# A change to a kernel

A Trainium2 kernel in Tile for eight cores. Each change is traced through the code before it is run; then its result is given, and at the end why.

## The inputs

From the reference program:

~~~python
kernel_name = 'mk_adj_resnorm_d2_adj_r2_957858'
~~~

The reference program's inputs, by name, type and shape, before any split over the cores:

~~~text
x: bfloat16 [16, 512, 512]
adj: bfloat16 [16, 512, 512]
L0_gnn_router_w: bfloat16 [512, 4]
L0_gnn_router_b: bfloat16 [4]
L0_gnn_expert_w: bfloat16 [4, 512, 512]
L0_gnn_bn_gamma: bfloat16 [4, 512]
L0_gnn_bn_beta: bfloat16 [4, 512]
L1_gnn_Wq: bfloat16 [512, 512]
L1_gnn_Wk: bfloat16 [512, 512]
L1_gnn_Wv: bfloat16 [512, 512]
L1_gnn_Wo: bfloat16 [512, 512]
~~~

## The kernel

This version passes the check below.

~~~python
import contextlib
from collections import deque
import numpy as np
import concourse.bass as bass
from concourse import mybir
from concourse.kernels.custom_comms.operand import get_peer_info
from concourse.libnrt import ArmIdentity
F32 = mybir.dt.float32
BF16 = mybir.dt.bfloat16
I32 = mybir.dt.int32
AF = mybir.ActivationFunctionType
ALU = mybir.AluOpType
AX = mybir.AxisListType
PE = mybir.EngineType.PE
POOL = mybir.EngineType.Pool
ACT = mybir.EngineType.Activation
DVE = mybir.EngineType.DVE
SP = mybir.EngineType.SP
NB = 2
N = 512
D = 512
T = 4
NE = 4
NH = 16
HD = 32
BN_EPS = 1e-5
LN_EPS = 1e-5
GROUPS = [list(range(8))]
def input_shard_spec():
    return {
        "x": (("core_a", "core_b", "hbm"), None, None),
        "adj": (("core_a", "core_b", "hbm"), None, None),
    }
def kernel(tc, ins, outs):
    nc = tc.nc
    x, adj, out = ins["x"], ins["adj"], outs[0]
    pid = nc.sync.partition_id()
    ident_np = np.eye(128, dtype=np.float32)
    sel_np = np.zeros((128, 16), np.float32)
    for p in range(128):
        sel_np[p, p % 8] = 1.0
    sel_np[0:8, 8] = 1.0
    sel_np[8:16, 9] = 1.0
    sel_np[:, 10:14] = np.arange(4)[None, :]
    ident_d = nc.inline_tensor(ident_np, "ident_f32")
    sel_d = nc.inline_tensor(sel_np, "sel_f32")
    pa_of = {}
    for k in range(128):
        a = ArmIdentity(k, n=128)
        pa_of[a.logical] = a.pa
    with contextlib.ExitStack() as st:
        cp = st.enter_context(tc.sbuf_pool(name="const", bufs=1))
        wp = st.enter_context(tc.sbuf_pool(name="work", bufs=1))
        pp = st.enter_context(tc.sbuf_pool(name="probs", bufs=2))
        sp = st.enter_context(tc.sbuf_pool(name="small", bufs=2))
        ps = st.enter_context(tc.psum_pool(name="ps", bufs=5))
        po = st.enter_context(tc.psum_pool(name="po", bufs=2))
        pf = st.enter_context(tc.psum_pool(name="pf", bufs=1))
        def bank(dt=F32):
            return ps.tile([128, 512 if dt == F32 else 1024], dt, name="s", tag="s")
        def olbank(dt=F32):
            return po.tile([128, 512 if dt == F32 else 1024], dt, name="ol", tag="ol")
        def fbank():
            return pf.tile([128, 512], F32, name="f", tag="f")
        st.enter_context(tc.manual_schedule(engines={PE, ACT, DVE, SP}))
        nc.scalar.preload_act_table_set("natural_log_exp_and_others")
        xn = [wp.tile([128, T, D], BF16, name=f"xn{b}", tag=f"A{b}") for b in range(NB)]
        an = [wp.tile([128, T, N], BF16, name=f"an{b}", tag=f"B{b}") for b in range(NB)]
        identf = cp.tile([128, 128], F32, name="identf")
        self32 = cp.tile([128, 16], F32, name="self32")
        rwb = cp.tile([128, T, NE], BF16, name="rwb")
        rbb = cp.tile([128, NE], BF16, name="rbb")
        gb = cp.tile([32, 128], BF16, name="gb")
        wraw = {}
        def load_w(w):
            wraw[w] = wp.tile([128, T, D], BF16, name=f"raw{w}", tag=f"R{w}")
            nc.sync.dma_start(out=wraw[w][:], in_=ins[f"L1_gnn_{w}"][:, :].rearrange("(t p) h -> p t h", p=128))
        nc.scalar.dma_start(out=identf[:], in_=ident_d[:, :])
        for b in range(NB):
            xv = x[b].rearrange("(t p) d -> p t d", p=128)
            av_ = adj[b].rearrange("(t p) m -> p t m", p=128)
            if b == 0:
                for i in range(2):
                    nc.sync.dma_start(out=xn[b][:, 2 * i : 2 * i + 2, :], in_=xv[:, 2 * i : 2 * i + 2, :])
                for i in range(2):
                    nc.sync.dma_start(out=an[b][:, 2 * i : 2 * i + 2, :], in_=av_[:, 2 * i : 2 * i + 2, :])
            else:
                nc.sync.dma_start(out=xn[b][:], in_=xv)
                nc.sync.dma_start(out=an[b][:], in_=av_)
        for w in ("Wq", "Wk"):
            load_w(w)
        nc.scalar.dma_start(out=rwb[:], in_=ins["L0_gnn_router_w"][:, :].rearrange("(t p) e -> p t e", p=128))
        nc.scalar.dma_start(out=rbb[:], in_=ins["L0_gnn_router_b"][:].partition_broadcast(128))
        nc.gpsimd.dma_start(out=self32[:], in_=sel_d[:, :])
        nc.gpsimd.dma_start(out=gb[0:16, :], in_=ins["L0_gnn_bn_gamma"][:, :].rearrange("e (t k) -> (e t) k", k=128))
        nc.gpsimd.dma_start(out=gb[16:32, :], in_=ins["L0_gnn_bn_beta"][:, :].rearrange("e (t k) -> (e t) k", k=128))
        warm = cp.tile([128, 512], BF16, name="warm")
        nc.vector.memset(warm[:], 0.0)
        def warm_pe(n):
            w = olbank()
            for _ in range(n):
                nc.tensor.matmul(w[:], lhsT=warm[:, 0:128], rhs=warm[:], start=True, stop=True)
        warm_pe(9)
        ones_f = cp.tile([128, 128], F32, name="ones_f")
        nc.vector.memset(ones_f[:], 1.0)
        ones32 = cp.tile([128, 32], BF16, name="ones32")
        nc.vector.memset(ones32[:], 1.0)
        eps = cp.tile([128, 1], F32, name="eps")
        nc.vector.memset(eps[:], LN_EPS)
        identb = cp.tile([128, 128], BF16, name="identb")
        nc.vector.tensor_copy(identb[:], identf[:])
        rwf = cp.tile([128, T, NE], F32, name="rwf")
        nc.vector.tensor_copy(rwf[:], rwb[:])
        def rsqrt_eps(dst, src):
            nc.scalar.activation(dst, src, AF.Ln, bias=eps[:])
            nc.scalar.activation(dst, dst, AF.Exp, scale=-0.5)
        xT = [wp.tile([128, T, N], BF16, name=f"xT{b}", tag=f"X{b}") for b in range(NB)]
        aT = [wp.tile([128, T, N], BF16, name=f"aT{b}", tag=f"D{b}") for b in range(NB)]
        eT = [wp.tile([128, T, N], BF16, name=f"eT{b}") for b in range(NB)]
        oT = [wp.tile([128, T, N], F32, name=f"oT{b}", tag=f"Z{b}") for b in range(NB)]
        tT = [wp.tile([128, T, N], BF16, name=f"tT{b}", tag=f"F{b}") for b in range(NB)]
        wsel = [wp.tile([128, T, D], BF16, name=f"wsel{b}", tag=f"C{b}") for b in range(NB)]
        ST = cp.tile([128, NB, T, 2], F32, name="ST")
        xs = cp.tile([128, NB, T], F32, name="xs")
        sc = cp.tile([1, NB, NE], F32, name="sc")
        oh1 = cp.tile([1, NB, NE], F32, name="oh1")
        oh = cp.tile([128, NB, NE], F32, name="oh")
        idx = cp.tile([1, NB], I32, name="idx")
        iota = self32[:, 10:14]
        def transpose4(src, outs_, t_outer):
            order = [(t, h) for t in range(T) for h in range(T)] if t_outer else [(t, h) for h in range(T) for t in range(T)]
            for t, h in order:
                nc.tensor.transpose(
                    outs_[h][:, t * 128 : (t + 1) * 128], src[:, t, h * 128 : (h + 1) * 128], identb[:]
                )
        def x_transpose(b):
            tps = [bank(BF16) for _ in range(T)]
            transpose4(xn[b], tps, b == 0)
            for h in range(T):
                nc.scalar.activation(xT[b][:, h, :], tps[h][:, 0:512], AF.Copy, accum_out=xs[:, b, h : h + 1])
        def adj_transpose(b):
            tps = [bank(BF16), olbank(BF16), olbank(BF16), bank(BF16)]
            transpose4(an[b], tps, b == 0)
            for m in range(T):
                nc.vector.tensor_copy(aT[b][:, m, :], tps[m][:, 0:512])
        def route(b):
            spm = fbank()
            for h in range(T):
                nc.tensor.matmul(
                    spm[0:1, 0:NE], lhsT=xs[:, b, h : h + 1], rhs=rwf[:, h, :], start=h == 0, stop=h == T - 1,
                )
            nc.vector.scalar_tensor_tensor(
                sc[:, b, :], spm[0:1, 0:NE], 1.0 / N, rbb[0:1, :], op0=ALU.mult, op1=ALU.add
            )
            mx = sp.tile([1, 1], F32, name="mx")
            nc.vector.tensor_reduce(mx[:], sc[:, b, :], axis=AX.X, op=ALU.max)
            pen = sp.tile([1, NE], F32, name="pen")
            nc.vector.tensor_scalar(pen[:], sc[:, b, :], mx[:], 4.0, op0=ALU.is_lt, op1=ALU.mult)
            nc.vector.tensor_tensor(pen[:], pen[:], iota[0:1, :], op=ALU.add)
            mi = sp.tile([1, 1], F32, name="mi")
            nc.vector.tensor_reduce(mi[:], pen[:], axis=AX.X, op=ALU.min)
            nc.vector.tensor_scalar_min(mi[:], mi[:], 3.0)
            nc.vector.tensor_copy(idx[:, b : b + 1], mi[:])
            nc.vector.tensor_scalar(oh1[:, b, :], iota[0:1, :], mi[:], None, op0=ALU.is_equal)
            ev = nc.sync.value_load(idx[0:1, b : b + 1], min_val=0, max_val=NE - 1)
            nc.sync.dma_start(
                out=wsel[b][:],
                in_=ins["L0_gnn_expert_w"][bass.ds(ev, 1), :, :].rearrange("e (t p) k -> p (e t) k", p=128),
            )
        def agg(b, extra_dve=None):
            for h in range(T):
                tps = bank()
                for m in range(T):
                    nc.tensor.matmul(
                        tps[:], lhsT=xn[b][:, m, h * 128 : (h + 1) * 128], rhs=aT[b][:, m, :],
                        start=m == 0, stop=m == T - 1,
                    )
                nc.vector.tensor_copy(tT[b][:, h, :], tps[:])
                if extra_dve:
                    extra_dve(h)
        def expert(b, extra_act=None, extra_dve=None):
            for k in range(T):
                ops = bank()
                for h in range(T):
                    nc.tensor.matmul(
                        ops[:], lhsT=wsel[b][:, h, k * 128 : (k + 1) * 128], rhs=tT[b][:, h, :],
                        start=h == 0, stop=h == T - 1,
                    )
                nc.scalar.activation(oT[b][:, k, :], ops[:], AF.Copy)
                bs = sp.tile([128, 6], F32, name="bs")
                nc.vector.bn_stats(bs[:], ops[:])
                nc.vector.bn_aggr(ST[:, b, k, :], bs[:])
                if extra_act:
                    extra_act(k)
                if extra_dve:
                    extra_dve(k)
        rsw = {w: cp.tile([128, T], F32, name=f"rs{w}") for w in ("Wq", "Wk", "Wv")}
        def row_mean(w, t):
            junk = sp.tile([128, D], BF16, name="junk")
            nc.scalar.activation(junk[:], wraw[w][:, t, :], AF.Copy, scale=1.0 / D, accum_out=rsw[w][:, t : t + 1])
        def center(w, t):
            nc.vector.tensor_scalar(wraw[w][:, t, :], wraw[w][:, t, :], rsw[w][:, t : t + 1], None, op0=ALU.subtract)
        x_transpose(0)
        adj_transpose(0)
        route(0)
        for t in range(T):
            row_mean("Wq", t)
        agg(0)
        x_transpose(1)
        adj_transpose(1)
        route(1)
        for w in ("Wv", "Wo"):
            load_w(w)
        ohp = fbank()
        nc.tensor.matmul(
            ohp[:, 0 : NB * NE], lhsT=ones_f[0:1, :], rhs=oh1[:].rearrange("p b e -> p (b e)"), start=True, stop=True
        )
        nc.vector.tensor_copy(oh[:].rearrange("p b e -> p (b e)"), ohp[:, 0 : NB * NE])
        ohs = cp.tile([16, NE], F32, name="ohs")
        nc.vector.tensor_scalar(ohs[:], oh[0:16, 0, :], self32[0:16, 8:9], None, op0=ALU.mult)
        nc.vector.scalar_tensor_tensor(ohs[:], oh[0:16, 1, :], self32[0:16, 9:10], ohs[:], op0=ALU.mult, op1=ALU.add)
        oha = cp.tile([128, NE], F32, name="oha")
        with tc.collective(replica_groups=GROUPS, shared_outs=[oha[:]], sems=1) as cc:
            (recv,) = cc.sems
            inc = cc.remote_dma_broadcast_einops(oha[:], ohs[:], remote_sem=recv, repeat="R p f -> S (R p) f")
            cc.wait_inc(recv, inc, acquire=[oha[:]])
        expert(0, extra_act=lambda k: row_mean("Wk", k))
        for t in range(T):
            row_mean("Wv", t)
        nc.scalar.activation(eT[0][:, 0:2], aT[0][:, 0:2], AF.Exp, scale=2.0)
        agg(1, extra_dve=lambda h: center("Wq", h))
        match = cp.tile([128, NB], F32, name="match")
        mtmp = cp.tile([128, NB, NE], F32, name="mtmp")
        nc.vector.tensor_tensor(
            mtmp[:], oh[:], oha[:].unsqueeze(1).to_broadcast([128, NB, NE]), op=ALU.mult
        )
        nc.vector.tensor_reduce(match[:], mtmp[:], axis=AX.X, op=ALU.add)
        expert(1, extra_dve=lambda k: center("Wk", k) if k < 3 else None)
        wT = {w: wp.tile([128, T, D], BF16, name=f"wT{w}") for w in ("Wq", "Wk", "Wv", "Wo")}
        def transpose_w(w, act=(1, 3), tiles=range(T)):
            for h in tiles:
                tp = bank(BF16)
                for t in range(T):
                    nc.tensor.transpose(tp[:, t * 128 : (t + 1) * 128], wraw[w][:, t, h * 128 : (h + 1) * 128], identb[:])
                if h in act:
                    nc.scalar.activation(wT[w][:, h, :], tp[:, 0:512], AF.Copy)
                else:
                    nc.vector.tensor_copy(wT[w][:, h, :], tp[:, 0:512])
        transpose_w("Wo", act=range(T))
        cps = olbank()
        nc.tensor.matmul(cps[:, 0:NB], lhsT=ones_f[:], rhs=match[:], start=True, stop=True)
        gps = olbank(BF16)
        nc.tensor.transpose(gps[:, 0:32], gb[:], identb[0:32, 0:32])
        transpose_w("Wq", act=(0, 1), tiles=range(2))
        nc.scalar.activation(eT[0][:, 2:4], aT[0][:, 2:4], AF.Exp, scale=2.0)
        nc.scalar.activation(eT[1][:, 2:4], aT[1][:, 2:4], AF.Exp, scale=2.0)
        sq = cp.tile([128, NB, T], F32, name="sq")
        nc.vector.tensor_tensor(sq[:], ST[:, :, :, 0], ST[:, :, :, 0], op=ALU.mult)
        nc.vector.tensor_tensor(ST[:, :, :, 1], ST[:, :, :, 1], sq[:], op=ALU.add)
        sps = fbank()
        nc.tensor.transpose(sps[0:16, 0:128], ST[:].rearrange("p b t s -> p (b t s)"), identf[:])
        stm = cp.tile([16, 128], F32, name="stm")
        nc.vector.tensor_copy(stm[:], sps[0:16, 0:128])
        sta = cp.tile([128, 128], F32, name="sta")
        with tc.collective(replica_groups=GROUPS, shared_outs=[sta[:]], sems=1) as cc:
            (recv,) = cc.sems
            inc = cc.remote_dma_broadcast_einops(sta[:], stm[:], remote_sem=recv, repeat="R p f -> S (R p) f")
            cc.wait_inc(recv, inc, acquire=[sta[:]])
        cnt = cp.tile([128, NB], F32, name="cnt")
        rcnt = cp.tile([128, NB], F32, name="rcnt")
        nc.vector.tensor_scalar(cnt[:], cps[:, 0:NB], 0.125, 1.0 / N, op0=ALU.mult, op1=ALU.max)
        nc.vector.reciprocal(rcnt[:], cnt[:])
        nc.vector.tensor_tensor(match[:], match[:], rcnt[:], op=ALU.mult)
        selm = cp.tile([128, NB, 8], F32, name="selm")
        nc.vector.tensor_tensor(
            selm[:], match[:].unsqueeze(2).to_broadcast([128, NB, 8]),
            self32[:, 0:8].unsqueeze(1).to_broadcast([128, NB, 8]), op=ALU.mult,
        )
        gbT = cp.tile([128, 2, NE, T], F32, name="gbT")
        nc.vector.tensor_copy(gbT[:], gps[:, 0:32].rearrange("p (a e t) -> p a e t", a=2, e=NE))
        gsel = cp.tile([128, 2, NB, T], F32, name="gsel")
        for b in range(NB):
            gtmp = sp.tile([128, 2, T, NE], F32, name="gtmp")
            nc.vector.tensor_tensor(
                gtmp[:],
                gbT[:].rearrange("p a e t -> p a t e"),
                oh[:, b, :].unsqueeze(1).unsqueeze(1).to_broadcast([128, 2, T, NE]),
                op=ALU.mult,
            )
            nc.vector.tensor_reduce(gsel[:, :, b, :], gtmp[:], axis=AX.X, op=ALU.add)
        center("Wk", 3)
        for t in range(T):
            center("Wv", t)
        transpose_w("Wq", tiles=(2, 3))
        transpose_w("Wk")
        transpose_w("Wv")
        warm_pe(2)
        pst = fbank()
        nc.tensor.matmul(pst[:, 0:16], lhsT=sta[:], rhs=selm[:].rearrange("p b c -> p (b c)"), start=True, stop=True)
        mv = pst[:, 0:16].rearrange("p (b t s) -> p b t s", b=NB, s=2)
        m2 = cp.tile([128, NB, T], F32, name="m2")
        mean = cp.tile([128, NB, T], F32, name="mean")
        nc.vector.tensor_copy(mean[:], mv[:, :, :, 0])
        nc.vector.tensor_tensor(m2[:], mean[:], mean[:], op=ALU.mult)
        nc.vector.tensor_tensor(m2[:], mv[:, :, :, 1], m2[:], op=ALU.subtract)
        av = cp.tile([128, NB, T], F32, name="av")
        bv = cp.tile([128, NB, T], F32, name="bv")
        rsqrt_eps(av[:], m2[:])
        nc.vector.tensor_tensor(av[:], av[:], gsel[:, 0], op=ALU.mult)
        nc.vector.tensor_tensor(bv[:], mean[:], av[:], op=ALU.mult)
        nc.vector.tensor_tensor(bv[:], gsel[:, 1], bv[:], op=ALU.subtract)
        warm_pe(7)
        chunks = [(0, 0, 2), (0, 2, 2), (1, 0, 2), (1, 2, 1), (1, 3, 1)]
        G = [wp.tile([128, 7, nt, D], BF16, name=f"G{i}") for i, (_, _, nt) in enumerate(chunks)]
        ob = [wp.tile([128, T, D], BF16, name=f"ob{b}", tag=["RWv", "RWo"][b]) for b in range(NB)]
        oTn = [wp.tile([128, T, N], BF16, name=f"oTn{b}", tag=["RWq", "RWk"][b]) for b in range(NB)]
        zT = [wp.tile([128, T, N], BF16, name=f"zT{b}", tag=f"F{b}") for b in range(NB)]
        zs = [wp.tile([128, T, N], BF16, name=f"zs{b}", tag=f"C{b}") for b in range(NB)]
        qT = [wp.tile([128, T, N], BF16, name=f"qT{b}", tag=f"A{b}") for b in range(NB)]
        kT = [wp.tile([128, T, N], BF16, name=f"kT{b}", tag=f"B{b}") for b in range(NB)]
        V = [wp.tile([128, T, D], BF16, name=f"V{b}", tag=f"D{b}") for b in range(NB)]
        rstd = [cp.tile([128, T], F32, name=f"rstd{b}") for b in range(NB)]
        rbc = [wp.tile([128, N], F32, name=f"rbc{b}") for b in range(NB)]
        zq = {}
        ys = {}
        def y_tile(b, k):
            y = ys[b, k] = sp.tile([128, N], BF16, name="y", bufs=4)
            nc.scalar.activation(y[:], oT[b][:, k, :], AF.Relu, scale=av[:, b, k : k + 1], bias=bv[:, b, k : k + 1])
        def z_tile(b, k, eng):
            if k == 0:
                zq[b] = wp.tile([128, T, N], BF16, name=f"zq{b}", tag="zq")
            nc.vector.tensor_tensor(zT[b][:, k, :], ys.pop((b, k))[:], xT[b][:, k, :], op=ALU.add)
            eng.tensor_tensor(zq[b][:, k, :], zT[b][:, k, :], zT[b][:, k, :], op=ALU.mult)
        def stats_mm(b, f, ks=range(T)):
            for k in ks:
                for t in range(T):
                    for i, src in enumerate((zT[b], zq[b])):
                        nc.tensor.matmul(
                            f[:, 2 * t + i : 2 * t + i + 1], lhsT=src[:, k, t * 128 : (t + 1) * 128],
                            rhs=ones32[:, 0:1], start=k == 0 and t == 0 and i == 0,
                            stop=k == T - 1 and t == T - 1 and i == 1,
                        )
        mzs, vzs = {}, {}
        def stats_dve(b, f):
            mz = mzs[b] = cp.tile([128, T, 2], F32, name=f"mz{b}")
            nc.vector.tensor_scalar(mz[:].rearrange("p t i -> p (t i)"), f[:, 0 : 2 * T], 1.0 / D, None, op0=ALU.mult)
            vz = vzs[b] = cp.tile([128, T], F32, name=f"vz{b}")
            nc.vector.tensor_tensor(vz[:], mz[:, :, 0], mz[:, :, 0], op=ALU.mult)
            nc.vector.tensor_tensor(vz[:], mz[:, :, 1], vz[:], op=ALU.subtract)
        def stats_act(b):
            rsqrt_eps(rstd[b][:], vzs[b][:])
        def bcast_mm(b, f):
            for t in range(T):
                nc.tensor.transpose(
                    f[:, t * 128 : (t + 1) * 128], rstd[b][:, t : t + 1].to_broadcast([128, 128]), identf[:]
                )
        def bcast_post(b, f):
            nc.vector.tensor_copy(rbc[b][:], f[:])
        def zscale(b):
            for k in range(T):
                nc.gpsimd.tensor_tensor(zs[b][:, k, :], zT[b][:, k, :], rbc[b][:], op=ALU.mult)
        def qk_mm(b, d, w, f):
            for h in range(T):
                nc.tensor.matmul(
                    f[:], lhsT=wT[w][:, h, d * 128 : (d + 1) * 128], rhs=zT[b][:, h, :], start=h == 0, stop=h == T - 1
                )
        def qk_post(b, d, w, f):
            dst = qT if w == "Wq" else kT
            nc.vector.tensor_tensor(dst[b][:, d, :], f[:], rbc[b][:], op=ALU.mult)
        def v_mm(b, t, f):
            for h in range(T):
                nc.tensor.matmul(
                    f[:], lhsT=zT[b][:, h, t * 128 : (t + 1) * 128], rhs=wT["Wv"][:, h, :], start=h == 0, stop=h == T - 1
                )
        def v_post(b, t, f):
            nc.vector.tensor_scalar(V[b][:, t, :], f[:], rstd[b][:, t : t + 1], None, op0=ALU.mult)
        def wo_mm(b, t, f, ds=range(T), first=True, last=True):
            for d in ds:
                nc.tensor.matmul(
                    f[:], lhsT=oTn[b][:, d, t * 128 : (t + 1) * 128], rhs=wT["Wo"][:, d, :],
                    start=first and d == ds[0], stop=False if not last else d == ds[-1],
                )
        def res_mm(b, t, f):
            for k in range(T):
                nc.tensor.matmul(
                    f[:, k * 128 : (k + 1) * 128], lhsT=zs[b][:, k, t * 128 : (t + 1) * 128], rhs=identb[:],
                    start=k == 0, stop=False,
                )
        lnv = {}
        def ln_copy(b, t, f):
            z2 = lnv[b, t] = sp.tile([128, D], F32, name="z2"), sp.tile([128, 3], F32, name="mvt")
            nc.vector.tensor_copy(z2[0][:], f[:])
        def ln_stats(b, t, src=None):
            z2, mvt = lnv[b, t]
            bs = sp.tile([128, 6], F32, name="lbs")
            nc.vector.bn_stats(bs[:], z2[:])
            nc.vector.bn_aggr(mvt[:, 0:2], bs[:])
        def ln_act(b, t):
            mvt = lnv[b, t][1]
            rsqrt_eps(mvt[:, 2:3], mvt[:, 1:2])
        def ln_out(b, t):
            z2, mvt = lnv.pop((b, t))
            nc.vector.tensor_scalar(
                ob[b][:, t, :], z2[:], mvt[:, 0:1], mvt[:, 2:3], op0=ALU.subtract, op1=ALU.mult
            )
        outv = out[:, :, :].rearrange("(r b) (t p) c -> b p r t c", b=NB, p=128)
        def send(i, cc):
            recv = cc.sems[i]
            g = G[i]
            b, t0, nt = chunks[i]
            for arm in tc.SwitchCoreId([POOL], n=128):
                r = arm.logical % 8
                base = arm.logical - r
                root = pa_of[base]
                if r == 0:
                    total = 0
                    for s in range(1, 8):
                        total += get_peer_info(pa_of[base + s], root).peer_dma_mask.bit_count()
                    cc.wait_entry_barrier(synchronizes=[g[:]])
                    cc.wait_inc(recv, total, acquire=[g[:]])
                else:
                    info = get_peer_info(arm.pa, root)
                    cc.remote_dma(
                        g[:, r - 1].rearrange("p t c -> p (t c)"),
                        ob[b][:, t0 : t0 + nt, :].rearrange("p t c -> p (t c)"),
                        remote_sem=recv, pid=info.peer_pid, routing_id=info.peer_routing_id,
                        dma_engine_mask=info.peer_dma_mask,
                    )
            nc.sync.dma_start(out=outv[b, :, 0, t0 : t0 + nt], in_=ob[b][:, t0 : t0 + nt, :], cond=pid == 0)
            for r in range(1, 8):
                nc.sync.dma_start(out=outv[b, :, r, t0 : t0 + nt], in_=g[:, r - 1], cond=pid == 0)
        units = deque()
        early, dve_jobs, act_jobs = {}, {}, {}
        def unit(mm, dve):
            units.append((mm, dve))
        def run_pe(g):
            if units:
                mm, dve = units.popleft()
                f = fbank()
                mm(f)
                early.setdefault(g, []).append(lambda: dve(f, g))
        def run(jobs, g):
            for fn in jobs.pop(g, []):
                fn()
        def qk_unit(b, d, w):
            unit(lambda f: qk_mm(b, d, w, f), lambda f, g: qk_post(b, d, w, f))
        def v_unit(b, t):
            unit(lambda f: v_mm(b, t, f), lambda f, g: v_post(b, t, f))
        def wo_unit(b, t, cc):
            def mm(f):
                res_mm(b, t, f)
                wo_mm(b, t, f, first=False)
            def post(f, g):
                ln_copy(b, t, f)
                dve_jobs.setdefault(g, []).append(lambda: ln_stats(b, t))
                act_jobs.setdefault(g + 1, []).append(lambda: ln_act(b, t))
                def finish():
                    ln_out(b, t)
                    for i, (cb, t0, nt) in enumerate(chunks):
                        if (cb, t0 + nt - 1) == (b, t):
                            send(i, cc)
                dve_jobs.setdefault(g + 1, []).append(finish)
            unit(mm, post)
        groups = []
        for b, n0, nw in ((0, 0, 256), (0, 256, 256), (1, 0, 256), (1, 256, 128), (1, 384, 128)):
            for q in range(T):
                for m0 in range(0, T, 512 // nw):
                    groups.append((b, n0, nw, q, range(m0, m0 + 512 // nw)))
        p2s, ols = {}, {}
        def scores(g):
            b, n0, nw, q, ms = groups[g]
            tiles = [bank() for _ in range(4)]
            for i, m in enumerate(ms):
                for j in range(4):
                    nc.tensor.matmul(
                        tiles[j][:, i * nw : (i + 1) * nw],
                        lhsT=kT[b][32 * j : 32 * j + 32, q, m * 128 : (m + 1) * 128],
                        rhs=qT[b][32 * j : 32 * j + 32, q, n0 : n0 + nw],
                        start=True, stop=True,
                    )
            return tiles
        def probs(g, tiles):
            b, n0, nw, q, ms = groups[g]
            nm = len(ms)
            p = pp.tile([128, 4, nm, nw], BF16, name="p", bufs=2)
            p2 = pp.tile([128, 4, nm, nw], BF16, name="p2", bufs=3)
            for j in range(4):
                nc.scalar.activation(
                    p[:, j], tiles[j][:].rearrange("p (a n) -> p a n", a=nm), AF.Exp, scale=float(D) ** -0.5
                )
                if j % 2:
                    for i in range(0, nm, 2):
                        nc.vector.tensor_tensor(
                            p2[:, j - 1 : j + 1, i : i + 2], p[:, j - 1 : j + 1, i : i + 2],
                            eT[b][:, ms[0] + i : ms[0] + i + 2, n0 : n0 + nw].unsqueeze(1).to_broadcast([128, 2, 2, nw]),
                            op=ALU.mult,
                        )
                if j == 1:
                    run(early, g)
            p2s[g] = p2
        def pv(g):
            b, n0, nw, q, ms = groups[g]
            if ms[0] == 0:
                ols[b, n0, q] = olbank()
            ol = ols[b, n0, q]
            p2 = p2s.pop(g)
            for i, m in enumerate(ms):
                for j in range(4):
                    h = 4 * q + j
                    nc.tensor.matmul(
                        ol[32 * j : 32 * j + 32, 0:nw], lhsT=V[b][:, m, h * 32 : h * 32 + 32], rhs=p2[:, j, i, :],
                        start=m == 0, stop=False,
                    )
                for j in range(4):
                    nc.tensor.matmul(
                        ol[32 * j : 32 * j + 32, nw : 2 * nw], lhsT=ones32[:], rhs=p2[:, j, i, :],
                        start=False, stop=m == T - 1,
                    )
        def normalize(g):
            b, n0, nw, q, ms = groups[g]
            if ms[-1] == T - 1:
                ol = ols.pop((b, n0, q))
                lr = sp.tile([128, nw], F32, name="lr")
                nc.scalar.activation(lr[:], ol[:, nw : 2 * nw], AF.Ln)
                nc.scalar.activation(lr[:], lr[:], AF.Exp, scale=-1.0)
                nc.vector.tensor_tensor(oTn[b][:, q, n0 : n0 + nw], ol[:, 0:nw], lr[:], op=ALU.mult)
        with tc.collective(
            replica_groups=GROUPS, shared_outs=[g[:] for g in G], sems=len(G),
            alternate_barrier_sems=True,
        ) as cc:
            for k in range(T):
                y_tile(0, k)
            y_tile(1, 0)
            fk, fq, f = olbank(), olbank(), fbank()
            for k in range(T):
                z_tile(0, k, nc.vector)
                for w, dst in (("Wk", fk), ("Wq", fq)):
                    nc.tensor.matmul(dst[:], lhsT=wT[w][:, k, 0:128], rhs=zT[0][:, k, :], start=k == 0, stop=k == T - 1)
                stats_mm(0, f, [k])
            nc.scalar.activation(eT[1][:, 0:2], aT[1][:, 0:2], AF.Exp, scale=2.0)
            stats_dve(0, f)
            stats_act(0)
            fk1 = bank()
            qk_mm(0, 1, "Wk", fk1)
            fb = bank()
            bcast_mm(0, fb)
            nc.scalar.activation(rbc[0][:], fb[:], AF.Copy)
            fv0, fv1 = bank(), fbank()
            v_mm(0, 0, fv0)
            qk_post(0, 0, "Wk", fk)
            qk_post(0, 0, "Wq", fq)
            qk_post(0, 1, "Wk", fk1)
            y_tile(1, 1)
            nc.scalar.activation(V[0][:, 0, :], fv0[:], AF.Copy, scale=rstd[0][:, 0:1])
            s0 = scores(0)
            v_mm(0, 1, fv1)
            early.setdefault(0, []).append(lambda: v_post(0, 1, fv1))
            late_v = {}
            for t in (2, 3):
                late_v[t] = olbank()
                v_mm(0, t, late_v[t])
                early.setdefault(t - 2, []).append(lambda t=t: v_post(0, t, late_v[t]))
            qk_unit(0, 1, "Wq")
            for d in (2, 3):
                qk_unit(0, d, "Wk")
                qk_unit(0, d, "Wq")
            def stats_post(f, g):
                stats_dve(1, f)
                act_jobs.setdefault(g, []).append(lambda: stats_act(1))
            unit(lambda f: stats_mm(1, f), stats_post)
            unit(lambda f: bcast_mm(1, f), lambda f, g: bcast_post(1, f))
            for t in range(T - 1):
                v_unit(1, t)
            wo_unit(0, 0, cc)
            wo_unit(0, 1, cc)
            for d in (0, 1):
                qk_unit(1, d, "Wk")
                qk_unit(1, d, "Wq")
            v_unit(1, 3)
            for d in (2, 3):
                qk_unit(1, d, "Wk")
                qk_unit(1, d, "Wq")
            wo_unit(0, 2, cc)
            wo_unit(0, 3, cc)
            last = len(groups) - 1
            dve_jobs[0] = [lambda: z_tile(1, 0, nc.gpsimd), lambda: y_tile(1, 2)]
            dve_jobs[1] = [lambda: z_tile(1, 1, nc.gpsimd), lambda: y_tile(1, 3)]
            dve_jobs[2] = [lambda: z_tile(1, 2, nc.gpsimd)]
            dve_jobs[3] = [lambda: z_tile(1, 3, nc.gpsimd)]
            dve_jobs.setdefault(4, []).append(lambda: zscale(0))
            dve_jobs.setdefault(15, []).append(lambda: zscale(1))
            for g in range(last + 1):
                if g == 26:
                    wo_unit(1, 0, cc)
                    wo_unit(1, 1, cc)
                if g == 30:
                    wo_unit(1, 2, cc)
                tiles = scores(g) if g else s0
                if g >= 2:
                    pv(g - 2)
                run_pe(g)
                probs(g, tiles)
                run(act_jobs, g)
                run(dve_jobs, g)
                if g >= 2:
                    normalize(g - 2)
            pv(last - 1)
            normalize(last - 1)
            run(act_jobs, last + 1)
            run(dve_jobs, last + 1)
            assert not units and not early and not act_jobs and not dve_jobs
            tail = bank()
            res_mm(1, 3, tail)
            wo_mm(1, 3, tail, ds=range(0, 3), first=False, last=False)
            pv(last)
            normalize(last)
            wo_mm(1, 3, tail, ds=range(3, 4), first=False)
            lnv[1, 3] = tail, sp.tile([128, 3], F32, name="mvt")
            ln_stats(1, 3)
            ln_act(1, 3)
            ln_out(1, 3)
            send(4, cc)
~~~

## The check

Each version is built for the chip and then run in the instruction-level simulator with its race detector on. The run must end, and the outputs must be finite and agree with the reference within bounds. A version can fail by a data race, a semaphore race, a deadlock, NaN or inf, wrong values, a read of memory that it has not written, or a refusal by the build. The simulator fills memory that was never written with NaN and refuses most reads of bytes that still belong to an earlier tile. Tile gives a tile its slot at its first write; tiles of one tag take their slots in the order in which the code first writes them, while other ready work may be reordered; a deadlock over slots is found when the kernel is built.

## Change 1, to the kernel above

~~~diff
--- before.py
+++ after.py
@@ -97,7 +97,7 @@
         warm = cp.tile([128, 512], BF16, name="warm")
         nc.vector.memset(warm[:], 0.0)
         def warm_pe(n):
-            w = olbank()
+            w = fbank()
             for _ in range(n):
                 nc.tensor.matmul(w[:], lhsT=warm[:, 0:128], rhs=warm[:], start=True, stop=True)
         warm_pe(9)
@@ -105,6 +105,8 @@
         nc.vector.memset(ones_f[:], 1.0)
         ones32 = cp.tile([128, 32], BF16, name="ones32")
         nc.vector.memset(ones32[:], 1.0)
+        inv_d = cp.tile([128, 1], BF16, name="inv_d")
+        nc.vector.memset(inv_d[:], 1.0 / D)
         eps = cp.tile([128, 1], F32, name="eps")
         nc.vector.memset(eps[:], LN_EPS)
         identb = cp.tile([128, 128], BF16, name="identb")
@@ -211,6 +213,25 @@
         route(1)
         for w in ("Wv", "Wo"):
             load_w(w)
+        def gsel_compute():
+            gps = olbank(BF16)
+            nc.tensor.transpose(gps[:, 0:32], gb[:], identb[0:32, 0:32])
+            nc.vector.tensor_copy(gbT[:], gps[:, 0:32].rearrange("p (a e t) -> p a e t", a=2, e=NE))
+            for b in range(NB):
+                gtmp = sp.tile([128, 2, T, NE], F32, name="gtmp")
+                nc.vector.tensor_tensor(
+                    gtmp[:],
+                    gbT[:].rearrange("p a e t -> p a t e"),
+                    oh[:, b, :].unsqueeze(1).unsqueeze(1).to_broadcast([128, 2, T, NE]),
+                    op=ALU.mult,
+                )
+                nc.vector.tensor_reduce(gsel[:, :, b, :], gtmp[:], axis=AX.X, op=ALU.add)
+        gbT = cp.tile([128, 2, NE, T], F32, name="gbT")
+        gsel = cp.tile([128, 2, NB, T], F32, name="gsel")
+        expert(0, extra_act=lambda k: row_mean("Wk", k), extra_dve=lambda k: center("Wq", k))
+        for t in range(T):
+            row_mean("Wv", t)
+        nc.scalar.activation(eT[0][:, 0:2], aT[0][:, 0:2], AF.Exp, scale=2.0)
         ohp = fbank()
         nc.tensor.matmul(
             ohp[:, 0 : NB * NE], lhsT=ones_f[0:1, :], rhs=oh1[:].rearrange("p b e -> p (b e)"), start=True, stop=True
@@ -224,18 +245,15 @@
             (recv,) = cc.sems
             inc = cc.remote_dma_broadcast_einops(oha[:], ohs[:], remote_sem=recv, repeat="R p f -> S (R p) f")
             cc.wait_inc(recv, inc, acquire=[oha[:]])
-        expert(0, extra_act=lambda k: row_mean("Wk", k))
-        for t in range(T):
-            row_mean("Wv", t)
-        nc.scalar.activation(eT[0][:, 0:2], aT[0][:, 0:2], AF.Exp, scale=2.0)
-        agg(1, extra_dve=lambda h: center("Wq", h))
+        agg(1, extra_dve=lambda h: center("Wk", h))
+        gsel_compute()
         match = cp.tile([128, NB], F32, name="match")
         mtmp = cp.tile([128, NB, NE], F32, name="mtmp")
         nc.vector.tensor_tensor(
             mtmp[:], oh[:], oha[:].unsqueeze(1).to_broadcast([128, NB, NE]), op=ALU.mult
         )
         nc.vector.tensor_reduce(match[:], mtmp[:], axis=AX.X, op=ALU.add)
-        expert(1, extra_dve=lambda k: center("Wk", k) if k < 3 else None)
+        expert(1, extra_dve=lambda k: center("Wv", k))
         wT = {w: wp.tile([128, T, D], BF16, name=f"wT{w}") for w in ("Wq", "Wk", "Wv", "Wo")}
         def transpose_w(w, act=(1, 3), tiles=range(T)):
             for h in tiles:
@@ -249,11 +267,7 @@
         transpose_w("Wo", act=range(T))
         cps = olbank()
         nc.tensor.matmul(cps[:, 0:NB], lhsT=ones_f[:], rhs=match[:], start=True, stop=True)
-        gps = olbank(BF16)
-        nc.tensor.transpose(gps[:, 0:32], gb[:], identb[0:32, 0:32])
-        transpose_w("Wq", act=(0, 1), tiles=range(2))
-        nc.scalar.activation(eT[0][:, 2:4], aT[0][:, 2:4], AF.Exp, scale=2.0)
-        nc.scalar.activation(eT[1][:, 2:4], aT[1][:, 2:4], AF.Exp, scale=2.0)
+        transpose_w("Wq", act=range(T))
         sq = cp.tile([128, NB, T], F32, name="sq")
         nc.vector.tensor_tensor(sq[:], ST[:, :, :, 0], ST[:, :, :, 0], op=ALU.mult)
         nc.vector.tensor_tensor(ST[:, :, :, 1], ST[:, :, :, 1], sq[:], op=ALU.add)
@@ -276,32 +290,22 @@
             selm[:], match[:].unsqueeze(2).to_broadcast([128, NB, 8]),
             self32[:, 0:8].unsqueeze(1).to_broadcast([128, NB, 8]), op=ALU.mult,
         )
-        gbT = cp.tile([128, 2, NE, T], F32, name="gbT")
-        nc.vector.tensor_copy(gbT[:], gps[:, 0:32].rearrange("p (a e t) -> p a e t", a=2, e=NE))
-        gsel = cp.tile([128, 2, NB, T], F32, name="gsel")
-        for b in range(NB):
-            gtmp = sp.tile([128, 2, T, NE], F32, name="gtmp")
-            nc.vector.tensor_tensor(
-                gtmp[:],
-                gbT[:].rearrange("p a e t -> p a t e"),
-                oh[:, b, :].unsqueeze(1).unsqueeze(1).to_broadcast([128, 2, T, NE]),
-                op=ALU.mult,
-            )
-            nc.vector.tensor_reduce(gsel[:, :, b, :], gtmp[:], axis=AX.X, op=ALU.add)
-        center("Wk", 3)
-        for t in range(T):
-            center("Wv", t)
-        transpose_w("Wq", tiles=(2, 3))
         transpose_w("Wk")
         transpose_w("Wv")
-        warm_pe(2)
+        for b in range(NB):
+            for h in range(2):
+                if b or h:
+                    nc.scalar.activation(
+                        eT[b][:, 2 * h : 2 * h + 2], aT[b][:, 2 * h : 2 * h + 2], AF.Exp, scale=2.0
+                    )
+        warm_pe(3)
         pst = fbank()
         nc.tensor.matmul(pst[:, 0:16], lhsT=sta[:], rhs=selm[:].rearrange("p b c -> p (b c)"), start=True, stop=True)
         mv = pst[:, 0:16].rearrange("p (b t s) -> p b t s", b=NB, s=2)
         m2 = cp.tile([128, NB, T], F32, name="m2")
         mean = cp.tile([128, NB, T], F32, name="mean")
         nc.vector.tensor_copy(mean[:], mv[:, :, :, 0])
-        nc.vector.tensor_tensor(m2[:], mean[:], mean[:], op=ALU.mult)
+        nc.vector.tensor_tensor(m2[:], mv[:, :, :, 0], mean[:], op=ALU.mult)
         nc.vector.tensor_tensor(m2[:], mv[:, :, :, 1], m2[:], op=ALU.subtract)
         av = cp.tile([128, NB, T], F32, name="av")
         bv = cp.tile([128, NB, T], F32, name="bv")
@@ -337,15 +341,16 @@
                     for i, src in enumerate((zT[b], zq[b])):
                         nc.tensor.matmul(
                             f[:, 2 * t + i : 2 * t + i + 1], lhsT=src[:, k, t * 128 : (t + 1) * 128],
-                            rhs=ones32[:, 0:1], start=k == 0 and t == 0 and i == 0,
+                            rhs=inv_d[:], start=k == 0 and t == 0 and i == 0,
                             stop=k == T - 1 and t == T - 1 and i == 1,
                         )
         mzs, vzs = {}, {}
         def stats_dve(b, f):
-            mz = mzs[b] = cp.tile([128, T, 2], F32, name=f"mz{b}")
-            nc.vector.tensor_scalar(mz[:].rearrange("p t i -> p (t i)"), f[:, 0 : 2 * T], 1.0 / D, None, op0=ALU.mult)
+            mz = f[:, 0 : 2 * T].rearrange("p (t i) -> p t i", i=2)
+            mc = mzs[b] = cp.tile([128, T], F32, name=f"mz{b}")
+            nc.vector.tensor_copy(mc[:], mz[:, :, 0])
             vz = vzs[b] = cp.tile([128, T], F32, name=f"vz{b}")
-            nc.vector.tensor_tensor(vz[:], mz[:, :, 0], mz[:, :, 0], op=ALU.mult)
+            nc.vector.tensor_tensor(vz[:], mz[:, :, 0], mc[:], op=ALU.mult)
             nc.vector.tensor_tensor(vz[:], mz[:, :, 1], vz[:], op=ALU.subtract)
         def stats_act(b):
             rsqrt_eps(rstd[b][:], vzs[b][:])
@@ -364,9 +369,9 @@
                 nc.tensor.matmul(
                     f[:], lhsT=wT[w][:, h, d * 128 : (d + 1) * 128], rhs=zT[b][:, h, :], start=h == 0, stop=h == T - 1
                 )
-        def qk_post(b, d, w, f):
+        def qk_post(b, d, w, f, rb=None, n=slice(0, N)):
             dst = qT if w == "Wq" else kT
-            nc.vector.tensor_tensor(dst[b][:, d, :], f[:], rbc[b][:], op=ALU.mult)
+            nc.vector.tensor_tensor(dst[b][:, d, n], f[:, n], (rbc[b] if rb is None else rb)[:, n], op=ALU.mult)
         def v_mm(b, t, f):
             for h in range(T):
                 nc.tensor.matmul(
@@ -427,14 +432,16 @@
                         dma_engine_mask=info.peer_dma_mask,
                     )
             nc.sync.dma_start(out=outv[b, :, 0, t0 : t0 + nt], in_=ob[b][:, t0 : t0 + nt, :], cond=pid == 0)
-            for r in range(1, 8):
-                nc.sync.dma_start(out=outv[b, :, r, t0 : t0 + nt], in_=g[:, r - 1], cond=pid == 0)
+            for t in range(nt):
+                nc.sync.dma_start(out=outv[b, :, 1:8, t0 + t], in_=g[:, :, t], cond=pid == 0)
         units = deque()
         early, dve_jobs, act_jobs = {}, {}, {}
         def unit(mm, dve):
             units.append((mm, dve))
         def run_pe(g):
-            if units:
+            if not units:
+                warm_pe(2)
+            else:
                 mm, dve = units.popleft()
                 f = fbank()
                 mm(f)
@@ -531,35 +538,33 @@
             for k in range(T):
                 y_tile(0, k)
             y_tile(1, 0)
+            y_tile(1, 1)
             fk, fq, f = olbank(), olbank(), fbank()
             for k in range(T):
                 z_tile(0, k, nc.vector)
                 for w, dst in (("Wk", fk), ("Wq", fq)):
                     nc.tensor.matmul(dst[:], lhsT=wT[w][:, k, 0:128], rhs=zT[0][:, k, :], start=k == 0, stop=k == T - 1)
                 stats_mm(0, f, [k])
-            nc.scalar.activation(eT[1][:, 0:2], aT[1][:, 0:2], AF.Exp, scale=2.0)
             stats_dve(0, f)
             stats_act(0)
-            fk1 = bank()
-            qk_mm(0, 1, "Wk", fk1)
+            fv0 = bank()
+            v_mm(0, 0, fv0)
             fb = bank()
             bcast_mm(0, fb)
             nc.scalar.activation(rbc[0][:], fb[:], AF.Copy)
-            fv0, fv1 = bank(), fbank()
-            v_mm(0, 0, fv0)
+            fk1 = bank()
+            qk_mm(0, 1, "Wk", fk1)
             qk_post(0, 0, "Wk", fk)
-            qk_post(0, 0, "Wq", fq)
-            qk_post(0, 1, "Wk", fk1)
-            y_tile(1, 1)
+            qk_post(0, 0, "Wq", fq, n=slice(0, 256))
             nc.scalar.activation(V[0][:, 0, :], fv0[:], AF.Copy, scale=rstd[0][:, 0:1])
             s0 = scores(0)
-            v_mm(0, 1, fv1)
-            early.setdefault(0, []).append(lambda: v_post(0, 1, fv1))
+            qk_post(0, 0, "Wq", fq, n=slice(256, 512))
+            qk_post(0, 1, "Wk", fk1)
             late_v = {}
-            for t in (2, 3):
-                late_v[t] = olbank()
+            for t, mk in ((1, olbank), (2, olbank), (3, fbank)):
+                late_v[t] = mk()
                 v_mm(0, t, late_v[t])
-                early.setdefault(t - 2, []).append(lambda t=t: v_post(0, t, late_v[t]))
+                early.setdefault(0 if t == 1 else 1, []).append(lambda t=t: v_post(0, t, late_v[t]))
             qk_unit(0, 1, "Wq")
             for d in (2, 3):
                 qk_unit(0, d, "Wk")
@@ -611,8 +616,9 @@
             assert not units and not early and not act_jobs and not dve_jobs
             tail = bank()
             res_mm(1, 3, tail)
-            wo_mm(1, 3, tail, ds=range(0, 3), first=False, last=False)
+            wo_mm(1, 3, tail, ds=range(0, 2), first=False, last=False)
             pv(last)
+            wo_mm(1, 3, tail, ds=range(2, 3), first=False, last=False)
             normalize(last)
             wo_mm(1, 3, tail, ds=range(3, 4), first=False)
             lnv[1, 3] = tail, sp.tile([128, 3], F32, name="mvt")
~~~

### Trace

1. The diff, hunk by hunk.
 - `warm_pe`: scratch moves from tag "ol" (pool `po`, 2 slots) to tag "f" (pool `pf`, `bufs=1`).
 - `inv_d`: new [128,1] BF16 constant, 1/512.
 - `gsel_compute`, `gbT`, `gsel`: moved up, with `gps` on tag "ol". `expert(0)`, the Wv row means and the first `eT[0]` Exp move ahead of the first collective.
 - The centers move: Wq in `expert(0)`, Wk in `agg(1)`, Wv in `expert(1)`.
 - `transpose_w("Wq")` becomes whole, with all copies on ACT. The other `eT` Exps move after the transposes. `warm_pe(3)` replaces `warm_pe(2)`.
 - `m2` and `stats_dve`: read PSUM directly with one SBUF operand; `stats_mm` uses `inv_d`.
 - `qk_post`: gains a column slice. `send`: output DMAs are grouped by t.
 - `run_pe`: warms through "f" when no unit is left.
 - Prologue: `y_tile(1,1)` earlier; `fv0`, `fb`, `fk1` reordered; the Wq post split in two; `late_v` for t=1,2,3 on `olbank, olbank, fbank`.
 - Tail: `wo_mm` split in 0..1, 2, 3.

2. Early "f" uses. `warm_pe(9)` writes the one slot; nothing reads it, so it frees after its matmuls. `spm` in `route(0)` and `route(1)` is read by the DVE `scalar_tensor_tensor`. `ohp` is copied to `oh`, and `sps` to `stm`. Then `warm_pe(3)` and `pst` follow. Every reader on DVE comes before anything on DVE that depends on the next "f" tile. These are safe.

3. Are the moved weight centers fed in time? `row_mean("Wq", t)` is issued on ACT after `route(0)`, before `expert(0)`, so `center("Wq", k)` has its `rsw`. `row_mean("Wk", k)` runs inside `expert(0)`, and `center("Wk", h)` in `agg(1)`. Wv's means follow `expert(0)`, and its centers are in `expert(1)`. All three `transpose_w` calls come later, and each tile is centered exactly once. This closes.

4. `gsel_compute()` is called after `nc.vector.tensor_copy(oh[:]...)`, and `gbT` and `gsel` are bound before the call. `gps` takes an "ol" slot after the `adj_transpose(1)` tiles, which DVE has copied by then. The later `cps` takes the next "ol" slot and is read by `cnt`; `gps` is already copied. No unwritten read appears here.

5. Operand rules. The Trainium skill's PSUM page says a VectorE instruction may take at most one PSUM tensor. `m2` reads `mv[:, :, :, 0]` with SBUF `mean`. `vz` reads `mz[:, :, 0]` with SBUF `mc`, then `mz[:, :, 1]` with SBUF `vz`. Each has one PSUM input. 1/512 is exact in BF16, and the sum scaled by it replaces the removed `1.0 / D`. `stats_mm` still uses one `start` per bank. Values agree.

6. The `eT` Exps read `aT` (tags D0, D1). Those tags are taken over by `V[0]` and `V[1]`, first written later, inside the last collective block. All three moved Exps precede that on ACT. `probs` reads `eT` later still. This closes.

7. `send` writes `outv[b, :, 1:8, t0 + t]` of shape [p, 7, c] from `g[:, :, t]`, [128, 7, 512]. For nt=2 there are two DMAs, covering the same rows as before.

8. Prologue "s" slots, five of them. `fv0`, `fb` and `fk1` take three, and `scores(0)` needs four: the two free ones plus those of `fv0` and `fb`. `fb` is read by the ACT copy to `rbc[0]`, and `fv0` by the ACT copy to `V[0][:, 0, :]`, both before any ACT work on `s0`. `fk1` stays until `qk_post(0, 1, "Wk", fk1)`, which depends on neither `s0` nor a later tile. `scores(0)` needs `qT` columns 0..255 only, as n0=0 and nw=256, and the first half-post writes exactly these. Columns 256..511 are written before group 8 needs them. This closes.

9. Prologue "ol" slots. `fk` and `fq` hold both. `late_v[1]` waits for `qk_post(0, 0, "Wk", fk)`, and `late_v[2]` for the second Wq half-post; both are on DVE before the loop. `early[0]` frees `late_v[1]` and `early[1]` frees `late_v[2]`. The first `pv` comes at g=2. This closes.

10. Prologue "f" slot. `f` from `stats_mm` is read by `stats_dve`, so it frees. Then `late_v[3] = fbank()` is written by `v_mm(0, 3, late_v[3])`. Its only reader is registered by `early.setdefault(0 if t == 1 else 1, [])`, so `v_post(0, 3)` is in `early[1]`. Does anything take "f" before it runs?

11. Loop at g=0: `tiles = s0`, no `pv`, then `run_pe(0)`. `units` starts with `qk_unit(0, 1, "Wq")`, so `f = fbank()` and `mm(f)` issues four matmuls on PE. With `bufs=1`, the first of them cannot get a slot until `late_v[3]` is released, that is until `v_post(0, 3)` has finished on DVE.

12. DVE order: `probs(0)` at j=1 calls `run(early, 0)`, whose list is [`v_post(0,1)`, `qk_post(0,1,"Wq", f)`]. The second reads the tile that the blocked matmuls must write. `v_post(0, 3)` is in `early[1]`, run in `probs(1)`, hence after that `qk_post` on DVE. `tc.manual_schedule(engines={PE, ACT, DVE, SP})` lists both PE and DVE, so their written order is kept and `v_post(0,3)` cannot be pulled forward.

13. The cycle: PE's qk matmul waits for the "f" slot; the slot waits for `v_post(0,3)` on DVE; that stands behind `qk_post(0,1,"Wq")` on DVE; and that waits for PE's qk matmul. Before the change, the "f" tile was `fv1`, with its post put in `early[0]` ahead of the unit's post, while the tiles for t=2 and 3 were on "ol". The new mapping puts the "f" tile in the later list.

14. Remaining places. `warm_pe(2)` in `run_pe` takes "f" after the preceding unit's post, which DVE issues one group earlier. In the tail, `oTn[1][:, 2]` for columns 384..511 is written by `normalize(last - 1)` before `ds=range(2, 3)`, and the final `ds=range(3, 4)` carries the stop. Both hold.

15. Weighing: steps 2 to 9 and 14 show no other fault. The cycle of step 13 does not depend on timing, since it needs only the single "f" slot and the fixed PE and DVE orders. The forecast is a deadlock over the slot of tag "f", found when the kernel is built.

Verdict before the run: it deadlocks (chance of passing: 3 in 100).

### Result

The version deadlocked.

~~~text
concourse.bass_interp.DeadlockException: Deadlock detected!
Tile f_822 (needed by I-823, InstMatmult from kernel.py::369) is waiting for a slot of tag 'f' (without tag= or offset=, a tile's tag is its name) of pool 'pf' (bufs=1); all of that tag's slots are held by f_817.
If the tiles on a line above must be live at the same time, raise bufs= for their tag or give some of them another tag.
Core 0, ins I-824, InstMatmult from kernel.py::369 deadlocked waiting for instruction I-823, InstMatmult from kernel.py::369 to start in instruction I-824
Core 0, ins I-825, InstMatmult from kernel.py::369 deadlocked waiting for instruction I-824, InstMatmult from kernel.py::369 to start in instruction I-825
Core 0, ins I-833, InstTensorTensor from kernel.py::374 deadlocked waiting for instruction I-826, InstMatmult from kernel.py::369 to complete in instruction I-833
Core 0, ins I-836, InstTensorTensor from kernel.py::500 deadlocked waiting for instruction I-833, InstTensorTensor from kernel.py::374 to start in instruction I-836
Core 0, ins I-838, InstTensorTensor from kernel.py::336 deadlocked waiting for instruction I-836, InstTensorTensor from kernel.py::500 to start in instruction I-838
Core 0, ins I-839, InstTensorTensor from kernel.py::337 deadlocked waiting for instruction I-838, InstTensorTensor from kernel.py::336 to complete in instruction I-839
Core 0, ins I-846, InstMatmult from kernel.py::482 deadlocked waiting for instruction I-826, InstMatmult from kernel.py::369 to start in instruction I-846
Core 0, ins I-847, InstMatmult from kernel.py::482 deadlocked waiting for instruction I-846, InstMatmult from kernel.py::482 to start in instruction I-847
Core 0, ins I-848, InstMatmult from kernel.py::482 deadlocked waiting for instruction I-847, InstMatmult from /opt
~~~

## Why change 1 failed

Another version passed the same check. Against the failing version:

~~~diff
--- before.py
+++ after.py
@@ -561,10 +561,13 @@
             qk_post(0, 0, "Wq", fq, n=slice(256, 512))
             qk_post(0, 1, "Wk", fk1)
             late_v = {}
-            for t, mk in ((1, olbank), (2, olbank), (3, fbank)):
+            for t, mk in ((1, fbank), (2, olbank), (3, olbank)):
                 late_v[t] = mk()
                 v_mm(0, t, late_v[t])
-                early.setdefault(0 if t == 1 else 1, []).append(lambda t=t: v_post(0, t, late_v[t]))
+                if t == 1:
+                    v_post(0, t, late_v[t])
+                else:
+                    early.setdefault(t - 2, []).append(lambda t=t: v_post(0, t, late_v[t]))
             qk_unit(0, 1, "Wq")
             for d in (2, 3):
                 qk_unit(0, d, "Wk")
~~~

Pool `pf` has `bufs=1`, so tag "f" has one slot. In the changed prologue, `(3, fbank)` puts `late_v[3]` in it, and `early.setdefault(0 if t == 1 else 1, [])` defers its only reader, `v_post(0, 3)`, to `early[1]`. At g=0, `run_pe(0)` pops `qk_unit(0, 1, "Wq")` and asks for another "f" tile. That tile is `f_822`, needed by I-823 at kernel.py::369, the line that the hunk header `+369,9` puts on the matmul of `qk_mm`; `f_817`, which holds the slot, is the tag's tile before it in the code, `late_v[3]`.

`early[0]` holds `v_post(0, 1)` and then the unit's `qk_post`. On DVE, I-833, at kernel.py::374, which by the same hunk is the tensor-tensor of `qk_post`, waits for I-826, the last of the unit's matmuls. `v_post(0, 3)` stands behind it, because `manual_schedule` lists PE and DVE and written order holds. So the matmul waits for the slot, the slot for `v_post(0, 3)`, and that one for the matmul.

The rule comes from the code (`bufs=1`, the deferred list) and from the message ("all of that tag's slots are held by f_817").

The repair gives "f" to t=1 and calls `v_post(0, t, late_v[t])` at once, before the loop. Tiles 2 and 3 go to `olbank`, with readers in `early[0]` and `early[1]`, before the first `pv` at g=2. This removes the cycle rather than silencing a check.

On a chip. The build stops while the instructions are being ordered, so no program exists and nothing reaches a chip.

The trace in hindsight. The forecast was right, and by the true cause. Step 10 found the deferred reader and steps 11 to 13 closed the cycle; the message's chain I-823, I-826, I-833 fits it. Recounted: four qk matmuls fit I-823 to I-826, with one "f" slot and two "ol" slots. Step 13's account of the passing kernel holds: there `fv1` was on "f" with its post in `early[0]`, queued ahead of the unit's `qk_post`. The result settles that the order on PE and DVE is kept. The build stopped there, so steps 2 to 9 and 14 are not run in this version; the passing version carries the hunks of steps 2 to 8 and 14 and ran clean, while the "ol" mapping of `late_v` in step 9 is changed by the repair.

To carry over. When a prologue tile is moved to a one-slot tag and its reader is deferred to a later loop trip, check whether an earlier trip asks for the same tag and whether its own reader stands ahead of the deferred one on the same in-order engine.
